# A change to a kernel

A Trainium2 kernel in raw Bass for eight cores. Each change is traced through the code before it is run; then its result is given, and at the end why.

## The inputs

From the reference program:

~~~python
kernel_name = 'mk_seq_preln_d1_jaxref_r8_61cbba'
_drawn_inputs = setup_inputs
def setup_inputs(seed: int=0):
    np.random.seed(seed)
    _w = jnp.asarray
    def _L0_attn_setup():
        import jax, jax.numpy as jnp
        import numpy as np
        B, S, D = (4, 256, 128)
        H, K = (16, 64)
        EPS = 0.001
        key = jax.random.key(seed)
        ks = jax.random.split(key, 11)
        s = 0.02
        return {'x': jax.random.normal(ks[0], (B, S, D), jnp.float32), 'Wq': jax.random.normal(ks[1], (D, H, K), jnp.float32) * s, 'bq': jnp.zeros((H, K), jnp.float32), 'Wk': jax.random.normal(ks[2], (D, H, K), jnp.float32) * s, 'bk': jnp.zeros((H, K), jnp.float32), 'Wv': jax.random.normal(ks[3], (D, H, K), jnp.float32) * s, 'bv': jnp.zeros((H, K), jnp.float32), 'Wo': jax.random.normal(ks[4], (H, K, D), jnp.float32) * s, 'bo': jnp.zeros((D,), jnp.float32), 'gamma': jnp.ones((D,), jnp.float32), 'beta': jnp.zeros((D,), jnp.float32)}
    _L0_attn_in = _L0_attn_setup()
    def _L0_ffn_setup():
        import jax, jax.numpy as jnp
        import numpy as np
        B, S, D = (4, 256, 128)
        EXP = 4
        H = EXP * D
        E = 8
        TOP_K = 2
        key = jax.random.key(seed)
        ks = jax.random.split(key, 8)
        scale1 = 1.0 / np.sqrt(D)
        scale2 = 1.0 / np.sqrt(H)
        x = jax.random.normal(ks[0], (B, S, D), dtype=jnp.float32)
        W1 = jax.random.uniform(ks[1], (E, D, H), jnp.float32, -scale1, scale1)
        b1 = jax.random.uniform(ks[2], (E, H), jnp.float32, -scale1, scale1)
        W2 = jax.random.uniform(ks[3], (E, H, D), jnp.float32, -scale2, scale2)
        b2 = jax.random.uniform(ks[4], (E, D), jnp.float32, -scale2, scale2)
        Wr = jax.random.uniform(ks[5], (D, E), jnp.float32, -scale1, scale1)
        br = jax.random.uniform(ks[6], (E,), jnp.float32, -scale1, scale1)
        return {'input_emb': x, 'W1': W1, 'b1': b1, 'W2': W2, 'b2': b2, 'Wr': Wr, 'br': br}
    _L0_ffn_in = _L0_ffn_setup()
    _d = {'L0_attn_x': _L0_attn_in['x'], 'L0_attn_Wq': _L0_attn_in['Wq'], 'L0_attn_bq': _L0_attn_in['bq'], 'L0_attn_Wk': _L0_attn_in['Wk'], 'L0_attn_bk': _L0_attn_in['bk'], 'L0_attn_Wv': _L0_attn_in['Wv'], 'L0_attn_bv': _L0_attn_in['bv'], 'L0_attn_Wo': _L0_attn_in['Wo'], 'L0_attn_bo': _L0_attn_in['bo'], 'L0_attn_gamma': _L0_attn_in['gamma'], 'L0_attn_beta': _L0_attn_in['beta'], 'L0_ffn_W1': _L0_ffn_in['W1'], 'L0_ffn_b1': _L0_ffn_in['b1'], 'L0_ffn_W2': _L0_ffn_in['W2'], 'L0_ffn_b2': _L0_ffn_in['b2'], 'L0_ffn_Wr': _L0_ffn_in['Wr'], 'L0_ffn_br': _L0_ffn_in['br']}
    _x0 = _d['L0_attn_x']
    _d['L0_attn_x'] = jax.random.normal(jax.random.fold_in(jax.random.key(seed), 1), (4, 1024, 128), dtype=_x0.dtype)
    del _x0
    return _d
def setup_inputs(seed=0):
    import zlib
    import numpy as np
    out = dict(_drawn_inputs(seed))
    spreads = {'L0_attn_bq': (0.0, 0.8),
     'L0_attn_bk': (0.0, 0.8),
     'L0_attn_bv': (0.0, 0.1),
     'L0_attn_bo': (0.0, 0.1),
     'L0_attn_gamma': (1.0, 0.2),
     'L0_attn_beta': (0.0, 0.1)}
    factors = {'L0_attn_Wq': 8.0,
     'L0_attn_Wk': 8.0,
     'L0_attn_Wv': 8.0,
     'L0_ffn_b1': 7.641,
     'L0_ffn_b2': 6.454}
    for name, (base, spread) in spreads.items():
        noise = np.random.default_rng([zlib.crc32(name.encode()), seed]).standard_normal(out[name].shape)
        drawn = base * np.exp(spread * noise) if base else spread * noise
        out[name] = jnp.asarray(drawn.astype(out[name].dtype))
    for name, factor in factors.items():
        out[name] = (out[name] * factor).astype(out[name].dtype)
    return out
~~~

## The kernel

This version passes the check below. Parts that the changes do not touch are left out, as marked.

~~~python
from contextlib import ExitStack
import numpy as np
import concourse.bass as bass
from concourse import mybir
ALU = mybir.AluOpType
ACT = mybir.ActivationFunctionType
AX = mybir.AxisListType
F32 = mybir.dt.float32
F16 = mybir.dt.float16
BF16 = mybir.dt.bfloat16
P = 128
CORES = 8
HEADS, HEAD = 16, 64
HK = HEADS * HEAD
EXPERTS, HIDDEN = 8, 512
PAIRS = HEADS // 2
KEYS, QUERIES = 1024, 512
KT, QT = KEYS // P, QUERIES // P
HALF = QUERIES // 2
HT = HALF // P
FC = HIDDEN // P
UNITS = EXPERTS * FC
ATTN_EPS, LN_EPS = 1e-3, 1e-5
SCALE = HEAD ** -0.5
HEADROOM = 8.0
# ... lines 26 to 28 left out
COLS = DUP0 + 4
G0, BETA0, BO0, BR0 = 0, P, 2 * P, 3 * P
ROWS = BR0 + EXPERTS
WF = 2 * P
SLOTS_STAGE = 4
LATE = 9
STEPS = 8
TOTAL = PAIRS * STEPS
LAG = 3
RING = 4
STACKS = 3
SPLIT = PAIRS - 2
def step_parts(g):
    p, s = divmod(g, STEPS)
    if p < SPLIT:
        return p, s // 4, range(2 * (s % 4), 2 * (s % 4) + 2), 0, QUERIES
    half, r = divmod(g - SPLIT * STEPS, STEPS)
    return SPLIT + r // 4, r // 2 % 2, range(4 * (r % 2), 4 * (r % 2) + 4), half * HALF, HALF
def closes(g):
    return step_parts(g)[2][-1] == KT - 1
CLOSING = [g for g in range(TOTAL) if closes(g)]
CLOSED = {(step_parts(g)[0], step_parts(g)[3] // HALF): n + 1 for n, g in enumerate(CLOSING)}
CLOSE_BANK = [6] * (2 * SPLIT) + [6, 5] * 3 + [6, 4]
FIRST_USE = {}
# ... lines 53 to 56 left out
FIRST = [(0, "k0"), (0, "q"), (0, "k1"), (1, "k0"), (1, "k1"), (1, "q"), (0, "v0")]
FIRST_BANK = [2, 3, 6, 7, 2, 3, 6]
BY_BANK6 = (0, "v1")
BY_POOL = FIRST[2:]
def through_bank7(g):
    p, s = divmod(g, STEPS)
    if p == 0:
        return [("proj", 2, "k0"), ("proj", 0, "v1"), ("rows", 0, 1), ("proj", 2, "k1"), ("proj", 2, "q"),
                ("proj", 1, "v0"), ("rows", 1, 0), ("proj", 1, "v1")][s]
    if p < SPLIT:
        return [("proj", p + 2, "k0"), ("rows", p, 1), ("proj", p + 2, "k1"), ("proj", p + 2, "q"),
                ("ctx", p - 1, 0), ("rows", p + 1, 0), ("proj", p + 1, "v0"), ("proj", p + 1, "v1")][s]
    return {0: ("rows", SPLIT, 1), 2: ("rows", SPLIT + 1, 0), 3: ("proj", SPLIT + 1, "v0"),
            4: ("proj", SPLIT + 1, "v1"), 5: ("rows", SPLIT + 1, 1), 6: ("ctx", SPLIT - 1, 0),
            8: ("ctx", SPLIT, 0), 11: CTX_BEHIND, 16: ("ctx", SPLIT, 1)}.get(g - SPLIT * STEPS)
CTX_BEHIND, LAST_USE = ("ctx", PAIRS - 1, 0), ("ctx", PAIRS - 1, 1)
PROJ = list(FIRST)
USES = [("proj",) + FIRST[3], ("rows", 0, 0)]
for _g in range(TOTAL + LAG):
    _u = through_bank7(_g)
    if _u:
        if _u[1:] != BY_BANK6:
            USES.append(_u)
        if _u[0] == "proj":
            PROJ.append(_u[1:])
USES.append(LAST_USE)
PROJ_AT = {what: i for i, what in enumerate(PROJ)}
LOW_AT = {what: i for i, what in enumerate(what for what in PROJ if what not in BY_POOL)}
ROWS_AT = {what[1:]: i for i, what in enumerate(u for u in USES if u[0] == "rows")}
CTX_AT = {what[1:]: i for i, what in enumerate(u for u in USES if u[0] == "ctx")}
FIRST_MAX, NATURAL_MAX = 8, 6
NATURAL = set(range(NATURAL_MAX)) | set(range(8, 12))
MAX_DONE = [8, 8, 9, 10, 12, 14, 15, 16]
MAX_FASTER = 44
def max_tiles(g):
    def done(i):
        if i < 0:
            return FIRST_MAX
        return MAX_DONE[i] if i < STEPS else min(i + 9 + max(0, min(i - MAX_FASTER, 4)), 8 * PAIRS)
    return range(done(g - 1), done(g))
UNIT, UNIT_BEFORE = {}, {}
_last = {}
def _take(use, unit):
    UNIT[use], UNIT_BEFORE[use] = unit, _last.get(unit)
    _last[unit] = use
for _m in range(FIRST_MAX):
    _take(("max", _m), 2 if _m % 2 == 0 else 0)
for _g in range(TOTAL):
    _units = (0, 2, 1) if any(max_tiles(i) for i in range(_g, TOTAL)) else (0, 1)
    for _u in [("scores", _g)] + [("max", m) for m in max_tiles(_g)]:
        _take(_u, min(_units, key=lambda unit: list(UNIT).index(_last[unit]) if unit in _last else -1))
def scores_first(g):
    return g == 1
def close_first(g):
    return g >= TOTAL - 4
def low_by_vector(g):
    return (STEPS <= g < MAX_FASTER and g % 4 == 3) or g in (53, 55, 56, 58, 60, 61, 63)
def lows_done(g, by_vector):
    return sum(1 for i in range(g + 1) if low_by_vector(i) == by_vector)
LOADS_BEHIND_ROWS = {STEPS - 2: (1, 2), 2 * STEPS - 3: (3, 4), 3 * STEPS - 3: (5, 6), 4 * STEPS - 3: (7, 8)}
LATE_STEP = {min(4 + 6 * i, 50): i for i in range(LATE)}
WARM = 20
WARM_BETWEEN = 3, 2
HLAG = 6
HBUF = 8
SLOTS = 2 * UNITS
LOGITS, LOGITS_SHIFTED, LOGITS_EXP, ROUTING = (2, 29), (3, 30), (4, 32), (6, 34)
ROUTING_REST, ROUTING_T, B2_TERM = (8, 35), (14, UNITS + 14), (16, UNITS + 16)
CONTEXT_LEFT, PAIR_BEFORE_LAST = {2: TOTAL - 2, 3: TOTAL - 1}, 4
LAST_CTX, LAST_OUT, NORM_B, RESIDUAL_B, NORMALISE_B, X2_B = 5, 8, 11, 17, 22, 25
X2_BANK = (3, 7)
HIGH_A, LOW_B, HIGH_C = 0, 32, 64
STACK_ROWS = HIGH_C + EXPERTS
ROUTING_STACK = HLAG + FC, 36
def hidden_low_by_vector(u):
    return u % 4 == 3
def hidden_lows(u, by_vector):
    return sum(1 for i in range(u + 1) if hidden_low_by_vector(i) == by_vector)
def build_program():
    nc = bass.Bass("TRN2", target_bir_lowering=False)
    dram = {}
    for name, shape in (("x", [P, KT, P]), ("w_first", [P, 3, WF]), ("w_rest", [P, 3, HK - WF]),
                        ("cols", [P, COLS]), ("rows", [1, ROWS]), ("wr", [P, EXPERTS]),
                        ("b2", [EXPERTS, P]), ("late", [LATE, P, HK])):
        dram[name] = nc.dram_tensor(name, shape, F32, kind="ExternalInput").ap()
    out = nc.dram_tensor("out", [P, QT, P], F32, kind="ExternalOutput").ap()
    stack = ExitStack()
    with stack:
        def sb(name, shape, dt):
            return stack.enter_context(nc.sbuf_tensor(name, shape, dt))
        def sem(name):
            return stack.enter_context(nc.semaphore(name))
        psum = stack.enter_context(nc.psum_tensor("psum", [P, 8, 512], F32))
        ident, ident16 = sb("ident", [P, P], F32), sb("ident16", [P, P], F16)
        xb = sb("xb", [P, KT, P], F32)
        xn = sb("xn", [P, KT, P], F32)
        xT_hi, xT_lo = sb("xT_hi", [P, KEYS], F16), sb("xT_lo", [P, KEYS], F16)
        cols = sb("cols_sb", [P, COLS], F32)
        rows = sb("rows_sb", [P, ROWS], F32)
        wr_sb, b2_sb = sb("wr_sb", [P, EXPERTS], F32), sb("b2_sb", [STACK_ROWS, P], F32)
        b2_stack = sb("b2_stack", [STACK_ROWS, P], F16)
        neg_half = sb("neg_half", [P, KT], F32)
# ... lines 159 to 171 left out
        rden = sb("rden", [P, 2, QT], F32)
        ctx = sb("ctx", [P, 2, QT, P], F32)
        cT_hi, cT_lo = sb("cT_hi", [P, PAIRS, QUERIES], F16), sb("cT_lo", [P, PAIRS, QUERIES], F16)
        y = sb("y", [P, QT, P], F32)
        st2, mv2 = sb("st2", [P, QT, 6], F32), sb("mv2", [P, 2, QT, 2], F32)
# ... lines 177 to 179 left out
        x2_hi, x2_lo = sb("x2_hi", [P, QUERIES], F16), sb("x2_lo", [P, QUERIES], F16)
        lg, lg2, ex, rest, wsel, rt = (sb(n, [P, QT, EXPERTS], F32)
                                       for n in ("lg", "lg2", "ex", "rest", "wsel", "rt"))
        top, rs = sb("top", [P, QT, 8], F32), sb("rs", [P, 2, QT], F32)
        rt_stack, rT = sb("rt_stack", [P, QT, STACK_ROWS], F16), sb("rT", [STACK_ROWS, QUERIES], F16)
        h32, h_lo = sb("h32", [P, HBUF, HALF], F32), sb("h_lo", [P, HBUF, HALF], F16)
        def high_half(ap):
            return ap.bitcast(BF16).rearrange("p (n two) -> p n two", two=2)[:, :, 1]
        s_x = [sem(f"x_loaded{i}") for i in range(2)]
        s_w0, s_w0r = sem("pair0_kq_weights_loaded"), sem("other_first_weights_loaded")
        s_table = sem("act_table_used")
        s_w1 = [sem(f"rest_of_{n}_weights_loaded") for n in "kqv"]
        s_cols, s_small = sem("bias_cols_loaded"), sem("small_loaded")
        s_late = [sem(f"late_loaded{i}") for i in range(SLOTS_STAGE)]
        s_ident16, s_b2_clear, s_b2_high, s_b2_low = (sem(n) for n in ("ident16_ready", "b2_cleared", "b2_hi_ready",
                                                                       "b2_lo_ready"))
        s_stack_clear, s_rt_high, s_rt_stack = (sem(n) for n in ("routing_stack_cleared", "routing_hi_ready",
                                                                 "routing_stack_ready"))
        s_ident0, s_ident, s_half = sem("ident_cleared"), sem("ident_ready"), sem("neg_half_ready")
        s_ones, s_one = sem("ones_rows_ready"), sem("ones_columns_ready")
        s_var, s_rstd = sem("ln1_variance"), sem("ln1_rstd")
        s_xn = sem("ln1_tile_done")
        s_xT, s_xTh, s_xTl = sem("xT_in_psum"), sem("xT_hi_ready"), sem("xT_lo_ready")
        s_w0h, s_w0l = sem("w0_hi_ready"), sem("w0_lo_ready")
        s_wh, s_whp, s_wl = sem("w_hi_ready"), sem("w_hi_by_gpsimd"), sem("w_lo_ready")
        s_lwh, s_lwl = sem("late_hi_ready"), sem("late_lo_ready")
        s_bo, s_beta = sem("bo_added"), sem("beta_added")
        s_pj, s_phi, s_plo = sem("projected"), sem("projection_hi"), sem("projection_lo")
        s_c32, s_plp = sem("projection_float32"), sem("projection_lo_by_gpsimd")
        s_kq = [sem(f"stacks_placed{b}") for b in range(STACKS)]
        s_lo1 = [sem(f"second_stacks_placed{b}") for b in range(STACKS)]
# ... lines 211 to 216 left out
        s_ct, s_cth, s_ctl = sem("ctx_transposed"), sem("ctx_T_hi"), sem("ctx_T_lo")
        s_wo, s_y = sem("attn_out_ready"), sem("attn_out_read")
        s_v2, s_r2, s_z = sem("ln_variance"), sem("ln_rstd"), sem("gamma_term_done")
        s_x1, s_x2 = sem("x1_ready"), sem("x2_ready")
# ... lines 221 to 225 left out
        s_hlp, s_hlv = sem("hidden_lo_by_gpsimd"), sem("hidden_lo_by_vector")
        s_w2, s_cb = sem("unit_multiplied"), sem("expert_added")
        s_out = [sem(f"out_stored{a}") for a in range(2)]
        s_ch = sem("vector_chain")
        def low_done(what):
            if what in BY_POOL:
                return s_plp, BY_POOL.index(what) + 1
            return s_plo, LOW_AT[what] + 1
        def projection_read(what):
            if what == (0, "k1"):
                return s_c32, 1
            return (s_phi, PROJ_AT[what] + 1) if what in BY_POOL else low_done(what)
        def unit_free(use):
            before = UNIT_BEFORE[use]
            return (s_exp, before[1] + 1) if before[0] == "scores" else (s_red, before[1] + 1)
        def unit_banks(use):
            return psum[:, 2 * UNIT[use]:2 * UNIT[use] + 2, :]
        def chunk32(k):
            return probs[:, 1 + k % 6 // 2, k % 2 * 512:(k % 2 + 1) * 512]
        def bank7_free(use):
            before = USES[USES.index(use) - 1]
            if before[0] == "proj":
                return projection_read(before[1:])
            if before[0] == "rows":
                return s_mr, ROWS_AT[before[1:]] + 1
            return s_ctl, CTX_AT[before[1:]] + 1
        def placed_before(pair):
            return pair // STACKS + 1
        def stacks_placed(pair):
            return s_kq[pair % STACKS], 16 * 8 * placed_before(pair)
        def second_stacks_placed(pair):
            return s_lo1[pair % STACKS], 16 * 2 * placed_before(pair)
        def proj_bank(i):
            if PROJ[i] == BY_BANK6:
                return 6
            return FIRST_BANK[i] if i < len(FIRST) else 7
        WHICH = {"k": 0, "q": 1, "v": 2}
        def ctx_queries(pair, half):
            return slice(0, QUERIES) if pair < SPLIT else slice(HALF * half, HALF * (half + 1))
        FIRST_PART = [(slice(0, 2), slice(P, WF)), (2, slice(0, WF))]
        def pair_bias(pair, piece):
            c = (BQ0 if piece[0] == "q" else BK0) + pair
            return cols[:, c:c + 1]
        def sync_program(sp):
            for i in range(2):
                sp.dma_start(xb[:, QT * i:QT * (i + 1), :], dram["x"][:, QT * i:QT * (i + 1), :]).then_inc(s_x[i], 16)
            sp.dma_start(stage[:, 0:2, 0:P], dram["w_first"][:, 0:2, 0:P]).then_inc(s_w0, 16)
            sp.dma_start(cols[:], dram["cols"]).then_inc(s_cols, 16)
            sp.dma_start(stage[:, 0:2, P:WF], dram["w_first"][:, 0:2, P:WF]).then_inc(s_w0r, 16)
            sp.dma_start(stage[:, 2, 0:WF], dram["w_first"][:, 2, :]).then_inc(s_w0r, 16)
            for n in range(3):
                sp.dma_start(stage[:, n, WF:HK], dram["w_rest"][:, n, :]).then_inc(s_w1[n], 16)
            def load_late(i):
                sp.dma_start(stage[:, (3 + i) % SLOTS_STAGE, :], dram["late"][i]).then_inc(s_late[(3 + i) % SLOTS_STAGE], 16)
            load_late(0)
            sp.dma_start(rows[:], dram["rows"].to_broadcast([P, ROWS])).then_inc(s_small, 16)
            sp.dma_start(wr_sb[:], dram["wr"]).then_inc(s_small, 16)
            sp.wait_ge(s_b2_clear, 1)
            for r in (HIGH_A, LOW_B, HIGH_C):
                sp.dma_start(b2_sb[r:r + EXPERTS, :], dram["b2"]).then_inc(s_small, 16)
            def place_k_high(pair):
                b = pair % STACKS
                sp.wait_ge(s_phi, PROJ_AT[pair, "k1"] + 1)
                for h in range(2):
                    r = slice(h * HEAD, (h + 1) * HEAD)
                    sp.dma_start(k_stack[0:HEAD, b, h, :], k_nat[r, pair % 2, 0, :]).then_inc(s_kq[b], 16)
                    sp.dma_start(k_stack[HEAD:P, b, h, :], k_nat[r, pair % 2, 0, :]).then_inc(s_kq[b], 16)
            def place_k_low(pair):
                b = pair % STACKS
                if pair == 0:
                    sp.wait_ge(*low_done((0, "k0")))
                sp.wait_ge(*low_done((pair, "k1")))
                for h in range(2):
                    sp.dma_start(k_one[0:HEAD, b, h, :],
                                 k_nat[h * HEAD:(h + 1) * HEAD, pair % 2, 1, :]).then_inc(s_lo1[b], 16)
            def place_q_high(pair):
                b = pair % STACKS
                sp.wait_ge(s_phi, PROJ_AT[pair, "q"] + 1)
                for h in range(2):
                    high = q_nat[h * HEAD:(h + 1) * HEAD, pair % 2, 0, :].unsqueeze(1).to_broadcast([HEAD, 2, QUERIES])
                    sp.dma_start(q_both[0:HEAD, b, h, :, :], high).then_inc(s_kq[b], 16)
            def place_q_low(pair):
                b = pair % STACKS
                sp.wait_ge(*low_done((pair, "q")))
                for h in range(2):
                    sp.dma_start(q_stack[HEAD:P, b, h, :],
                                 q_nat[h * HEAD:(h + 1) * HEAD, pair % 2, 1, :]).then_inc(s_kq[b], 16)
# ... lines 313 to 320 left out
            for g in range(TOTAL):
                use = through_bank7(g)
                if use and use[0] == "proj":
                    if use[2] == "k1":
                        if use[1] >= STACKS:
                            sp.wait_ge(s_S, STEPS * (use[1] - STACKS + 1))
                        place_k_high(use[1])
                        place_k_low(use[1])
                    if use[2] == "q" and use[1] >= 2:
                        place_q_high(use[1])
                        place_q_low(use[1])
                if g in LOADS_BEHIND_ROWS:
                    sp.wait_ge(s_row[0], 16 * (use[1] + 1))
                    for i in LOADS_BEHIND_ROWS[g]:
                        if i < SLOTS_STAGE:
                            sp.wait_ge(s_wl, i + 2)
                        else:
                            sp.wait_ge(s_lwl, i - SLOTS_STAGE + 1)
                        load_late(i)
            for a in range(2):
                sp.wait_ge(s_cb, EXPERTS * (a + 1))
                sp.dma_start(out[:, HT * a:HT * (a + 1), :], xb[:, HT * a:HT * (a + 1), :]).then_inc(s_out[a], 16)
            for a in range(2):
                sp.wait_ge(s_out[a], 16)
        def project(pe, what):
            i = PROJ_AT[what]
            pair, piece = what
            bank = proj_bank(i)
            hp = slice(pair * P, (pair + 1) * P)
            n = WHICH[piece[0]]
            wh, wl = w_hi[:, n, hp], w_lo[:, n, hp]
            if piece[0] == "v":
                for t in range(4):
                    c = slice((4 * int(piece[1]) + t) * P, (4 * int(piece[1]) + t + 1) * P)
                    o = psum[:, bank, t * P:(t + 1) * P]
                    pe.matmul(o, xT_hi[:, c], wh, start=True, stop=False)
                    pe.matmul(o, xT_hi[:, c], wl, start=False, stop=False)
                    ins = pe.matmul(o, xT_lo[:, c], wh, start=False, stop=True)
            else:
                c = slice(512, 1024) if piece[:2] == "k1" else slice(0, 512)
                pe.matmul(psum[:, bank, :], wh, xT_hi[:, c], start=True, stop=False)
                if what == (0, "k0"):
                    pe.wait_ge(s_w0l, 1)
                pe.matmul(psum[:, bank, :], wl, xT_hi[:, c], start=False, stop=False)
                if what in ((0, "k0"), (0, "k1")):
                    pe.wait_ge(s_xTl, 1 + int(piece[1]))
                ins = pe.matmul(psum[:, bank, :], wh, xT_lo[:, c], start=False, stop=True)
            ins.then_inc(s_pj, 1)
        def tensor_program(pe):
            pe.wait_ge(s_ident, 1)
            def keep_warm(n):
                for i in range(n):
                    pe.matmul(psum[:, 5, 0:P], ident[:], ident[:], start=True, stop=True)
# ... lines 374 to 380 left out
            def max_tile(m):
# ... lines 382 to 390 left out
                if UNIT_BEFORE["max", m]:
                    pe.wait_ge(*unit_free(("max", m)))
                for i in range(2):
                    ins = pe.matmul(unit_banks(("max", m))[:, i, :], q[:, t * P:(t + 1) * P],
                                    k[:, i * 512:(i + 1) * 512], start=True, stop=True)
                ins.then_inc(s_mx, 1)
            def rows_of_max(pair, h):
                pe.wait_ge(s_red, 8 * pair + 4 * h + 4)
                pe.wait_ge(*bank7_free(("rows", pair, h)))
                pe.transpose(psum[0:QT, 7, 0:P], mcol[:, pair % 2, h, :], ident[:]).then_inc(s_mt, 1)
            def transpose_ctx(pair, half, use):
                pe.wait_ge(s_ctx, CLOSED[pair, half])
                pe.wait_ge(*bank7_free(use))
                for t in range(QT) if pair < SPLIT else range(HT * half, HT * (half + 1)):
                    ins = pe.transpose(psum[:, 7, t * P:(t + 1) * P], ctx[:, pair % 2, t, :], ident[:])
                ins.then_inc(s_ct, 1)
# ... lines 407 to 430 left out
            def third_unit_free(pe):
                pe.wait_ge(s_red, 8 * PAIRS)
                pe.wait_ge(s_exp, 1 + max(g for g in range(TOTAL) if UNIT["scores", g] == 2))
            def context(g):
                pair, h, keys, q0, nq = step_parts(g)
                n = sum(1 for c in CLOSING if c < g)
                bank = CLOSE_BANK[n]
                if keys[0] == 0:
                    if bank == 4:
                        pe.wait_ge(s_y, 1)
                    elif bank in CLOSE_BANK[:n]:
                        pe.wait_ge(s_ctx, 1 + max(i for i in range(n) if CLOSE_BANK[i] == bank))
                    elif bank == 5:
                        third_unit_free(pe)
# ... lines 445 to 450 left out
                if low_by_vector(g):
                    pe.wait_ge(s_lod, lows_done(g, True))
                else:
                    pe.wait_ge(s_lop, lows_done(g, False))
                for i, kt in enumerate(keys):
                    v = v_ext[:, pair % 2, kt, h, :]
# ... lines 457 to 467 left out
            def attn_out(a, pairs):
                if pairs[0] == 0:
# ... lines 470 to 472 left out
                    else:
                        pe.wait_ge(s_ctx, 1 + max(n for n in range(len(CLOSING)) if CLOSE_BANK[n] == 5))
                pe.wait_ge(s_ctl, CTX_AT[pairs[-1], a if pairs[-1] >= SPLIT else 0] + 1)
                for p in pairs:
                    wh, wl = late_hi[:, 0, p * P:(p + 1) * P], late_lo[:, 0, p * P:(p + 1) * P]
# ... lines 478 to 486 left out
            def transpose_x2(a):
                pe.wait_ge(s_x2, a + 1)
                if a == 0:
                    pe.wait_ge(s_exp, TOTAL)
                else:
                    pe.wait_ge(s_ctl, len(CTX_AT))
                for t in range(HT):
                    ins = pe.transpose(psum[:, X2_BANK[a], t * P:(t + 1) * P], x2[:, HT * a + t, :], ident[:])
                ins.then_inc(s_x2t, 1)
            def first_projection(i):
                if i == 0:
                    pe.wait_ge(s_xTh, 1)
                if i == 2:
                    pe.wait_ge(s_xTh, 2)
                if FIRST[i] in ((1, "k0"), (0, "v0")):
                    pe.wait_ge(s_wl, 1 if FIRST[i][0] == 1 else 2)
                if FIRST_BANK[i] in FIRST_BANK[:i]:
                    before = max(j for j in range(i) if FIRST_BANK[j] == FIRST_BANK[i])
                    pe.wait_ge(*projection_read(FIRST[before]))
                project(pe, FIRST[i])
# ... lines 507 to 552 left out
            def logits(a):
                pe.wait_ge(s_x2f, a + 1)
                if a == 0:
                    pe.wait_ge(s_ctx, len(CLOSING) - 1)
                else:
                    pe.wait_ge(s_acc, 1)
                for t in range(HT):
                    c = slice((HT * a + t) * P, (HT * a + t + 1) * P)
                    ins = pe.matmul(psum[:, 6, t * EXPERTS:(t + 1) * EXPERTS], x2T[:, c], wr_sb[:],
                                    start=True, stop=True)
                ins.then_inc(s_lg, 1)
            def transpose_routing(a):
                pe.wait_ge(s_rt_stack, a + 1)
                pe.wait_ge(s_ident16, 1)
                for t in range(HT):
                    ins = pe.transpose(psum[0:STACK_ROWS, 6, t * P // 2:(t + 1) * P // 2].bitcast(F16),
                                       rt_stack[:, HT * a + t, :], ident16[:])
                ins.then_inc(s_rtt, 1)
            def b2_term(a):
                pe.wait_ge(s_rts, a + 1)
                pe.wait_ge(s_b2_low, 1)
                for t in range(HT):
                    ins = pe.matmul(psum[:, 6, t * P:(t + 1) * P], rT[:, (HT * a + t) * P:(HT * a + t + 1) * P],
                                    b2_stack[:], start=True, stop=True)
                ins.then_inc(s_b2, 1)
            def first_product(u):
# ... lines 579 to 584 left out
                if u >= 3:
                    pe.wait_ge(s_h32, u - 2)
                e, c = divmod(s, FC)
                w = slice(e % 2 * HIDDEN + c * P, e % 2 * HIDDEN + (c + 1) * P)
                wh, wl = late_hi[:, 1 + e // 2, w], late_lo[:, 1 + e // 2, w]
                q = slice(a * HALF, (a + 1) * HALF)
                o = psum[:, u % 3, 0:HALF]
                pe.matmul(o, wh, x2_hi[:, q], start=True, stop=False)
                pe.matmul(o, wl, x2_hi[:, q], start=False, stop=False)
                if s == 0:
                    pe.wait_ge(s_x2l, a + 1)
                pe.matmul(o, wh, x2_lo[:, q], start=False, stop=True).then_inc(s_h, 1)
            def second_product(u):
                a, s = divmod(u, UNITS)
                ge, c = divmod(u, FC)
                if c == 0 and ge >= 2:
                    pe.wait_ge(s_cb, ge - 1)
                if u == 0:
                    pe.wait_ge(s_ctx, len(CLOSING))
                    pe.wait_ge(s_x2f, 1)
                if hidden_low_by_vector(u):
                    pe.wait_ge(s_hlv, hidden_lows(u, True))
                else:
                    pe.wait_ge(s_hlp, hidden_lows(u, False))
                w = slice(s % 8 * P, (s % 8 + 1) * P)
                wh, wl = late_hi[:, 5 + s // 8, w], late_lo[:, 5 + s // 8, w]
                hh = high_half(h32[:, u % HBUF, :])
                for t in range(HT):
                    o = psum[:, 3 + ge % 2, t * P:(t + 1) * P]
                    r = slice(t * P, (t + 1) * P)
                    pe.matmul(o, hh[:, r], wh, start=(c == 0 and t == 0), stop=False, skip_group_check=True)
                    pe.matmul(o, hh[:, r], wl, start=False, stop=False, skip_group_check=True)
                    ins = pe.matmul(o, h_lo[:, u % HBUF, r], wh, start=False, stop=(c == FC - 1),
                                    skip_group_check=True)
                ins.then_inc(s_w2, 1)
            for u in range(SLOTS + HLAG):
                if u < SLOTS:
                    first_product(u)
                if u == LOGITS[0]:
                    logits(0)
                if u in CONTEXT_LEFT:
                    context(CONTEXT_LEFT[u])
                if u == PAIR_BEFORE_LAST:
                    attn_out(1, [SPLIT])
                if u == LAST_CTX:
                    transpose_ctx(*LAST_USE[1:], LAST_USE)
                if u == LAST_OUT:
                    attn_out(1, [PAIRS - 1])
                if u == X2_B:
                    transpose_x2(1)
                if u == LOGITS[1]:
# ... lines 636 to 642 left out
        def scalar_program(act):
            act.wait_ge(s_half, 1)
            nc.scalar.activation(rt[:, 0, :], neg_half[:], ACT.Copy).then_inc(s_table, 1)
            def first_weights_high(part):
                n, c = FIRST_PART[part]
                act.wait_ge(s_w0r, 32)
                nc.scalar.activation(w_hi[:, n, c], stage[:, n, c], ACT.Copy).then_inc(s_wh, 1)
            def x_high(i):
                act.wait_ge(s_xT, i + 1)
                nc.scalar.activation(xT_hi[:, i * 512:(i + 1) * 512], psum[:, i, :], ACT.Copy).then_inc(s_xTh, 1)
            def projection_high(what):
# ... lines 654 to 670 left out
                if piece[0] == "v":
                    c = int(piece[1])
                    if pair >= 2:
                        last = max(g for g in range(TOTAL) if step_parts(g)[0] == pair - 2)
                        act.wait_ge(s_pv, last + 1)
                    nc.scalar.activation(v_ext[:, pair % 2, 4 * c:4 * c + 4, :, 0:HEAD],
                                         src.rearrange("p (t h k) -> p t h k", t=4, h=2), ACT.Copy).then_inc(s_phi, 1)
# ... lines 678 to 690 left out
            def rows_of_max(pair, h):
                i = ROWS_AT[pair, h]
                act.wait_ge(s_mt, i + 1)
                if pair >= 2:
                    act.wait_ge(s_row[h], 16 * (pair - 1))
                nc.scalar.activation(mrow[:, pair % 2, h, :], psum[0:QT, 7, 0:P], ACT.Copy,
                                     bias=HEADROOM / SCALE, scale=-1.0).then_inc(s_mr, 1)
                act.wait_ge(s_mr, i + 1)
                act.dma_start(q_max[HEAD:HEAD + 1, pair % STACKS, h, :], mrow[:, pair % 2, h, :]).then_inc(s_row[h], 16)
            def ctx_high(pair, half):
                q = ctx_queries(pair, half)
                act.wait_ge(s_ct, CTX_AT[pair, half] + 1)
                nc.scalar.activation(cT_hi[:, pair, q], psum[:, 7, q], ACT.Identity,
                                     bias=cols[:, BV0 + pair:BV0 + pair + 1]).then_inc(s_cth, 1)
# ... lines 705 to 715 left out
            def read_bank7(use):
                if use and use[0] == "proj":
                    projection_high(use[1:])
                elif use and use[0] == "rows":
                    rows_of_max(use[1], use[2])
                elif use and use[0] == "ctx":
                    ctx_high(use[1], use[2])
            for g in range(TOTAL):
# ... lines 724 to 729 left out
                elif g > 0:
                    act.wait_ge(s_plp, min(2 * g, len(BY_POOL)))
                nc.scalar.activation(probs[:, g % RING, :],
                                     unit_banks(("scores", g)).rearrange("p a b -> p (a b)"),
# ... lines 734 to 740 left out
            def x2_high(a):
                act.wait_ge(s_x2t, a + 1)
                q = slice(a * HALF, (a + 1) * HALF)
                nc.scalar.activation(x2_hi[:, q], psum[:, X2_BANK[a], 0:HALF], ACT.Copy).then_inc(s_x2h, 1)
            def x2_full(a):
                q = slice(a * HALF, (a + 1) * HALF)
                act.wait_ge(s_x2l, a + 1)
                nc.scalar.activation(x2T[:, q], psum[:, X2_BANK[a], 0:HALF], ACT.Copy).then_inc(s_x2f, 1)
            def logits_exp(a):
                act.wait_ge(s_lgr, a + 1)
                tt = slice(HT * a, HT * (a + 1))
                nc.scalar.activation(ex[:, tt, :], lg2[:, tt, :], ACT.Exp).then_inc(s_le, 1)
            def routing_copy(a):
                act.wait_ge(s_rtt, a + 1)
                nc.scalar.activation(rT[:, a * HALF:(a + 1) * HALF], psum[0:STACK_ROWS, 6, 0:HALF // 2].bitcast(F16),
                                     ACT.Copy).then_inc(s_rts, 1)
            x2_high(0)
            ctx_high(SPLIT, 1)
            x2_full(0)
            for u in range(SLOTS):
                act.wait_ge(s_h, u + 1)
                if u >= HBUF:
                    act.wait_ge(s_w2, u - HBUF + 1)
                s = u % UNITS
                nc.scalar.activation(h32[:, u % HBUF, :], psum[:, u % 3, 0:HALF], ACT.Relu,
                                     bias=cols[:, B10 + s:B10 + s + 1]).then_inc(s_h32, 1)
                if u == LOGITS_EXP[0]:
                    logits_exp(0)
                if u == LAST_CTX:
                    ctx_high(*LAST_USE[1:])
                if u == X2_B:
                    x2_high(1)
                    x2_full(1)
                if u == LOGITS_EXP[1]:
                    logits_exp(1)
                if u in ROUTING_T:
                    routing_copy(u // UNITS)
        def gpsimd_program(pool):
            nc.gpsimd.memset(ident[:], 0.0).then_inc(s_ident0, 1)
            nc.gpsimd.memset(neg_half[:], -0.5).then_inc(s_half, 1)
            pool.wait_ge(s_ident0, 1)
            nc.gpsimd.affine_select(out=ident[:], in_=ident[:], compare_op=ALU.not_equal, fill=1.0, base=0,
                                    pattern=[[-1, P]], channel_multiplier=1).then_inc(s_ident, 1)
            pool.wait_ge(s_half, 1)
            pool.wait_ge(s_ident, 1)
# ... lines 786 to 790 left out
            def first_root(i):
                pool.wait_ge(s_var, i + 1)
                tt = slice(QT * i, QT * (i + 1))
                nc.gpsimd.tensor_tensor(rstd[:, tt], var_eps[:, tt], neg_half[:, tt], ALU.pow).then_inc(s_rstd, 1)
            def weights_high(n):
                pool.wait_ge(s_w1[n], 16)
                nc.gpsimd.tensor_copy(w_hi[:, n, WF:HK], stage[:, n, WF:HK]).then_inc(s_whp, 1)
            def first_weights_low(part):
                n, c = FIRST_PART[part]
                pool.wait_ge(s_wh, part + 1)
                nc.gpsimd.tensor_tensor(w_lo[:, n, c], stage[:, n, c], w_hi[:, n, c], ALU.subtract).then_inc(s_wl, 1)
            def weights_low(n):
                c = slice(WF, HK)
                pool.wait_ge(s_whp, 1 + n)
                nc.gpsimd.tensor_tensor(w_lo[:, n, c], stage[:, n, c], w_hi[:, n, c], ALU.subtract).then_inc(s_wl, 1)
# ... lines 806 to 849 left out
            def root(a, which):
                pool.wait_ge(s_v2, 2 * a + which + 1)
                tt = slice(HT * a, HT * (a + 1))
                nc.gpsimd.tensor_tensor(rstd2[:, which, tt], var_eps2[:, which, tt], neg_half[:, tt],
                                        ALU.pow).then_inc(s_r2, 1)
# ... lines 855 to 883 left out
        def vector_program(dve):
            links = [0]
            def link(ins):
                links[0] += 1
                ins.then_inc(s_ch, 1)
                dve.wait_ge(s_ch, links[0])
            def variance(tiles, st_, mv_, ve, eps):
                for t in tiles:
                    ins = nc.vector.bn_aggr(mv_[:, t, :], st_[:, t, :])
                link(ins)
                tt = slice(tiles[0], tiles[-1] + 1)
                return nc.vector.tensor_scalar(ve[:, tt], mv_[:, tt, 1], eps, None, ALU.add)
# ... lines 896 to 898 left out
            def statistics(i):
                tiles = range(QT * i, QT * (i + 1))
                dve.wait_ge(s_x[i], 16)
                for t in tiles:
                    ins = nc.vector.bn_stats(st[:, t, :], xb[:, t, :])
                link(ins)
                variance(tiles, st, mv, var_eps, LN_EPS).then_inc(s_var, 1)
            def normalise(i):
                dve.wait_ge(s_rstd, i + 1)
                for t in range(QT * i, QT * (i + 1)):
                    nc.vector.tensor_scalar(xn[:, t, :], xb[:, t, :], mv[:, t, 0:1], rstd[:, t:t + 1],
                                            ALU.subtract, ALU.mult).then_inc(s_xn, 1)
            def x_low(i):
                dve.wait_ge(s_xTh, i + 1)
                c = slice(i * 512, (i + 1) * 512)
                nc.vector.tensor_tensor(xT_lo[:, c], psum[:, i, :], xT_hi[:, c], ALU.subtract).then_inc(s_xTl, 1)
# ... lines 915 to 933 left out
            def reduce_tile(m):
                pair, h, t = m // 8, m // 4 % 2, m % 4
                dve.wait_ge(s_mx, m + 1)
                if t == 0 and pair >= 2:
                    dve.wait_ge(s_mt, ROWS_AT[pair - 2, h] + 1)
                nc.vector.reduce_max(mcol[:, pair % 2, h, t:t + 1], unit_banks(("max", m)), AX.XY).then_inc(s_red, 1)
            def ctx_low(pair, half):
                q = ctx_queries(pair, half)
                dve.wait_ge(s_cth, CTX_AT[pair, half] + 1)
                nc.vector.scalar_tensor_tensor(cT_lo[:, pair, q], psum[:, 7, q], cols[:, BV0 + pair:BV0 + pair + 1],
                                               cT_hi[:, pair, q], ALU.add, ALU.subtract).then_inc(s_ctl, 1)
# ... lines 945 to 958 left out
            def probs_low(g):
                dve.wait_ge(s_exp, g + 1)
                p = probs[:, g % RING, :]
                nc.vector.tensor_tensor(probs_lo[:, g % RING, :], p, high_half(p), ALU.subtract).then_inc(s_lod, 1)
# ... lines 963 to 996 left out
            def attn_norm(a):
# ... lines 998 to 1000 left out
                nc.vector.tensor_tensor(y[:, tt, :], psum[:, 4 + a, 0:HALF].rearrange("p (t d) -> p t d", t=HT),
                                        xn[:, tt, :], ALU.add).then_inc(s_y, 1)
                dve.wait_ge(s_y, a + 1)
                for t in range(HT * a, HT * (a + 1)):
                    ins = nc.vector.bn_stats(st2[:, t, :], y[:, t, :])
# ... lines 1006 to 1025 left out
            def normalise2(a):
                dve.wait_ge(s_r2, 2 * a + 2)
                for t in range(HT * a, HT * (a + 1)):
                    ins = nc.vector.tensor_scalar(x2[:, t, :], xb[:, t, :], mv2[:, 1, t, 0:1], rstd2[:, 1, t:t + 1],
                                                  ALU.subtract, ALU.mult)
                ins.then_inc(s_x2, 1)
            def x2_low(a):
                dve.wait_ge(s_x2h, a + 1)
                q = slice(a * HALF, (a + 1) * HALF)
                nc.vector.tensor_tensor(x2_lo[:, q], psum[:, X2_BANK[a], 0:HALF], x2_hi[:, q],
                                        ALU.subtract).then_inc(s_x2l, 1)
            def shift_logits(a):
                tt = slice(HT * a, HT * (a + 1))
                dve.wait_ge(s_lg, a + 1)
                link(nc.vector.tensor_tensor(lg[:, tt, :],
                                             psum[:, 6, 0:HT * EXPERTS].rearrange("p (t e) -> p t e", t=HT),
                                             rows[:, BR0:BR0 + EXPERTS].unsqueeze(1).to_broadcast([P, HT, EXPERTS]),
                                             ALU.add))
                link(nc.vector.reduce_max(rs[:, 0, tt], lg[:, tt, :], AX.X))
                nc.vector.tensor_tensor(lg2[:, tt, :], lg[:, tt, :],
                                        rs[:, 0, tt].unsqueeze(2).to_broadcast([P, HT, EXPERTS]),
                                        ALU.subtract).then_inc(s_lgr, 1)
            def routing(a):
                tiles = range(HT * a, HT * (a + 1))
                dve.wait_ge(s_le, a + 1)
                for t in tiles:
                    ins = nc.vector.max(top[:, t, :], ex[:, t, :])
                link(ins)
# ... lines 1054 to 1067 left out
            def routing_stack(a):
                tt = slice(HT * a, HT * (a + 1))
                dve.wait_ge(s_stack_clear, 1)
                dve.wait_ge(s_rt, a + 1)
                high = rt_stack[:, tt, HIGH_A:HIGH_A + EXPERTS]
                nc.vector.tensor_copy(rt_stack[:, tt, HIGH_C:HIGH_C + EXPERTS], rt[:, tt, :])
                nc.vector.tensor_copy(high, rt[:, tt, :]).then_inc(s_rt_high, 1)
                dve.wait_ge(s_rt_high, a + 1)
                nc.vector.tensor_tensor(rt_stack[:, tt, LOW_B:LOW_B + EXPERTS], rt[:, tt, :], high,
                                        ALU.subtract).then_inc(s_rt_stack, 1)
            def add_b2(a):
                tt = slice(HT * a, HT * (a + 1))
                dve.wait_ge(s_b2, a + 1)
                dve.wait_ge(s_cb, EXPERTS * a + 2)
                nc.vector.tensor_tensor(xb[:, tt, :], psum[:, 6, 0:HALF].rearrange("p (t d) -> p t d", t=HT),
                                        xb[:, tt, :], ALU.add).then_inc(s_acc, 1)
            def add_expert(ge):
                a, e = divmod(ge, EXPERTS)
                dve.wait_ge(s_w2, FC * (ge + 1))
                if ge > 0:
                    dve.wait_ge(s_cb, ge)
                if e == 0:
                    dve.wait_ge(s_rt, a + 1)
                if e == 2:
                    dve.wait_ge(s_acc, a + 1)
                for t in range(HT):
                    q = HT * a + t
                    ins = nc.vector.scalar_tensor_tensor(xb[:, q, :], psum[:, 3 + ge % 2, t * P:(t + 1) * P],
                                                         rt[:, q, e:e + 1], xb[:, q, :], ALU.mult, ALU.add)
                ins.then_inc(s_cb, 1)
            def hidden_low(u):
                dve.wait_ge(s_h32, u + 1)
                h = h32[:, u % HBUF, :]
                nc.vector.tensor_tensor(h_lo[:, u % HBUF, :], h, high_half(h), ALU.subtract).then_inc(s_hlv, 1)
            for g in range(TOTAL):
                attention_step(g)
                if g == TOTAL - 5:
                    attn_norm(0)
                if g == TOTAL - 3:
                    residual(0)
            x2_low(0)
            close_context(TOTAL - LAG)
            ctx_low(SPLIT, 1)
            probs_low(TOTAL - 1)
            for u in range(SLOTS + HLAG + 1):
                if u >= 1 and u - 1 < SLOTS and hidden_low_by_vector(u - 1):
                    hidden_low(u - 1)
                if u >= HLAG + FC and (u - HLAG) % FC == 0:
                    add_expert((u - HLAG) // FC - 1)
                if u in ROUTING_STACK:
                    routing_stack(u // UNITS)
                if u == LOGITS_SHIFTED[0]:
                    shift_logits(0)
                if u - 1 in CONTEXT_LEFT and closes(CONTEXT_LEFT[u - 1]):
                    close_context(CONTEXT_LEFT[u - 1])
                if u == LAST_CTX + 1:
# ... lines 1124 to 1146 left out
            def _(sp):
                sync_program(sp)
            @block.scalar
            def _(act):
                scalar_program(act)
            @block.gpsimd
            def _(pool):
                gpsimd_program(pool)
            @block.tensor
            def _(pe):
                tensor_program(pe)
            @block.vector
            def _(dve):
                vector_program(dve)
    return nc
def kernel(L0_attn_x, L0_attn_Wq, L0_attn_bq, L0_attn_Wk, L0_attn_bk, L0_attn_Wv, L0_attn_bv, L0_attn_Wo,
# ... lines 1163 to 1165 left out
    def columns(b):
        return np.asarray(b).reshape(-1, P).T
# ... lines 1168 to 1171 left out
    twice = [np.tile(np.asarray(b)[h], 2)[:, None] for b in (L0_attn_bk, L0_attn_bq) for h in range(2)]
# ... lines 1173 to 1189 left out
~~~

## The check

Each version is built for the chip and then run in the instruction-level simulator with its race detector on. The run must end, and the outputs must be finite and agree with the reference within bounds. A version can fail by a data race, a semaphore race, a deadlock, NaN or inf, wrong values, a read of memory that it has not written, or a refusal by the build. The simulator fills memory that was never written with NaN and refuses most reads of bytes that still belong to an earlier tile. The race detector takes semaphore waits and drains, with what follows from them, as order. Queue order serves between TensorE's matmuls and transposes, except in the row-tile case below; on another engine it does not order a compute instruction's write after an earlier compute instruction's read, whatever the distance. It also counts as data races, when nothing orders them, two engines on one PSUM bank and 32-partition quadrant, reads included; two matmuls from different row tiles of one tiling mode into one bank and quadrant; and two Pool instructions in which different Q7 cores both read or both write the same 16 partitions, the cores being counted from each operand's start partition. A wait on an engine's compute instruction covers its earlier compute instructions. Most reads of SBUF or PSUM bytes last written under another tensor's name are refused, padding included.

## Change 1, to the kernel above

~~~diff
--- before.py
+++ after.py
@@ -68,7 +68,7 @@
                 ("ctx", p - 1, 0), ("rows", p + 1, 0), ("proj", p + 1, "v0"), ("proj", p + 1, "v1")][s]
     return {0: ("rows", SPLIT, 1), 2: ("rows", SPLIT + 1, 0), 3: ("proj", SPLIT + 1, "v0"),
             4: ("proj", SPLIT + 1, "v1"), 5: ("rows", SPLIT + 1, 1), 6: ("ctx", SPLIT - 1, 0),
-            8: ("ctx", SPLIT, 0), 11: CTX_BEHIND, 16: ("ctx", SPLIT, 1)}.get(g - SPLIT * STEPS)
+            9: ("ctx", SPLIT, 0), 11: CTX_BEHIND, 16: ("ctx", SPLIT, 1)}.get(g - SPLIT * STEPS)
 CTX_BEHIND, LAST_USE = ("ctx", PAIRS - 1, 0), ("ctx", PAIRS - 1, 1)
 PROJ = list(FIRST)
 USES = [("proj",) + FIRST[3], ("rows", 0, 0)]
@@ -92,7 +92,7 @@
     def done(i):
         if i < 0:
             return FIRST_MAX
-        return MAX_DONE[i] if i < STEPS else min(i + 9 + max(0, min(i - MAX_FASTER, 4)), 8 * PAIRS)
+        return MAX_DONE[i] if i < STEPS else min(i + 9 + max(0, min(i - MAX_FASTER + 1, 5)), 8 * PAIRS)
     return range(done(g - 1), done(g))
 UNIT, UNIT_BEFORE = {}, {}
 _last = {}
@@ -129,7 +129,7 @@
 STACK_ROWS = HIGH_C + EXPERTS
 ROUTING_STACK = HLAG + FC, 36
 def hidden_low_by_vector(u):
-    return u % 4 == 3
+    return u % 4 == 3 and u not in (11, 15)
 def hidden_lows(u, by_vector):
     return sum(1 for i in range(u + 1) if hidden_low_by_vector(i) == by_vector)
 def build_program():
@@ -195,6 +195,7 @@
                                                                        "b2_lo_ready"))
         s_stack_clear, s_rt_high, s_rt_stack = (sem(n) for n in ("routing_stack_cleared", "routing_hi_ready",
                                                                  "routing_stack_ready"))
+        s_w2_first, s_last = sem("last_product_first_tile"), sem("last_expert_added")
         s_ident0, s_ident, s_half = sem("ident_cleared"), sem("ident_ready"), sem("neg_half_ready")
         s_ones, s_one = sem("ones_rows_ready"), sem("ones_columns_ready")
         s_var, s_rstd = sem("ln1_variance"), sem("ln1_rstd")
@@ -269,6 +270,7 @@
         def sync_program(sp):
             for i in range(2):
                 sp.dma_start(xb[:, QT * i:QT * (i + 1), :], dram["x"][:, QT * i:QT * (i + 1), :]).then_inc(s_x[i], 16)
+            sp.wait_ge(s_x[0], 16)
             sp.dma_start(stage[:, 0:2, 0:P], dram["w_first"][:, 0:2, 0:P]).then_inc(s_w0, 16)
             sp.dma_start(cols[:], dram["cols"]).then_inc(s_cols, 16)
             sp.dma_start(stage[:, 0:2, P:WF], dram["w_first"][:, 0:2, P:WF]).then_inc(s_w0r, 16)
@@ -338,7 +340,10 @@
                             sp.wait_ge(s_lwl, i - SLOTS_STAGE + 1)
                         load_late(i)
             for a in range(2):
-                sp.wait_ge(s_cb, EXPERTS * (a + 1))
+                if a == 0:
+                    sp.wait_ge(s_cb, EXPERTS)
+                else:
+                    sp.wait_ge(s_last, HT)
                 sp.dma_start(out[:, HT * a:HT * (a + 1), :], xb[:, HT * a:HT * (a + 1), :]).then_inc(s_out[a], 16)
             for a in range(2):
                 sp.wait_ge(s_out[a], 16)
@@ -616,6 +621,8 @@
                     pe.matmul(o, hh[:, r], wl, start=False, stop=False, skip_group_check=True)
                     ins = pe.matmul(o, h_lo[:, u % HBUF, r], wh, start=False, stop=(c == FC - 1),
                                     skip_group_check=True)
+                    if u == SLOTS - 1 and t == 0:
+                        ins.then_inc(s_w2_first, 1)
                 ins.then_inc(s_w2, 1)
             for u in range(SLOTS + HLAG):
                 if u < SLOTS:
@@ -770,6 +777,7 @@
                     ctx_high(*LAST_USE[1:])
                 if u == X2_B:
                     x2_high(1)
+                if u == X2_B + 1:
                     x2_full(1)
                 if u == LOGITS_EXP[1]:
                     logits_exp(1)
@@ -1083,7 +1091,9 @@
                                         xb[:, tt, :], ALU.add).then_inc(s_acc, 1)
             def add_expert(ge):
                 a, e = divmod(ge, EXPERTS)
-                dve.wait_ge(s_w2, FC * (ge + 1))
+                last = ge == 2 * EXPERTS - 1
+                if not last:
+                    dve.wait_ge(s_w2, FC * (ge + 1))
                 if ge > 0:
                     dve.wait_ge(s_cb, ge)
                 if e == 0:
@@ -1092,9 +1102,14 @@
                     dve.wait_ge(s_acc, a + 1)
                 for t in range(HT):
                     q = HT * a + t
+                    if last:
+                        dve.wait_ge(*((s_w2_first, 1) if t == 0 else (s_w2, FC * (ge + 1))))
                     ins = nc.vector.scalar_tensor_tensor(xb[:, q, :], psum[:, 3 + ge % 2, t * P:(t + 1) * P],
                                                          rt[:, q, e:e + 1], xb[:, q, :], ALU.mult, ALU.add)
-                ins.then_inc(s_cb, 1)
+                    if last:
+                        ins.then_inc(s_last, 1)
+                if not last:
+                    ins.then_inc(s_cb, 1)
             def hidden_low(u):
                 dve.wait_ge(s_h32, u + 1)
                 h = h32[:, u % HBUF, :]
~~~

### Trace

1. Hunks, in order.
 - `through_bank7`: `("ctx", SPLIT, 0)` goes from offset 8 to 9, so g=56 becomes 57 (bank 7, `USES`).
 - `max_tiles`: `min(i - MAX_FASTER + 1, 5)`, which alters the tile counts from i=44 and the `UNIT` map.
 - `hidden_low_by_vector`: u=11 and 15 leave VectorE (`s_hlv`/`s_hlp`, `h_lo`).
 - New semaphores `s_w2_first`, `s_last`.
 - `sync_program`: a wait on `s_x[0]` at 16; the second output store waits on `s_last` at HT instead of `s_cb` at 16.
 - `second_product`: at u=63, t=0, `s_w2_first` is incremented.
 - `scalar_program`: `x2_full(1)` moves from u=25 to u=26.
 - `add_expert`: ge=15 waits per tile and increments `s_last` per tile instead of `s_cb`.

2. The ctx move. SPLIT=6, STEPS=8, so the use now sits at g=57. Between the old and new places the offset table has no key 9 and the next is 11, so the order in `USES` is the same: `("ctx",5,0)`, `("ctx",6,0)`, `("ctx",7,0)`, `("ctx",6,1)`. `CTX_AT` and `bank7_free` keep their values. `transpose_ctx` waits on `s_ctx` at `CLOSED[6,0]`; that pair's half 0 closes at g=51, well before. Whether an `attn_out(0, ...)` call sits at g=56 or 57 in the tensor queue is in left-out lines; no verdict rests on it.

3. The max tiles. Old counts at i=43,44,45,46,48 are 52, 53, 55, 57, 61; new counts are 52, 54, 56, 58, 62, and i=50 gives min(64,64)=64. The ranges stay contiguous, and no tile is skipped. Tile 56, the first of pair 7, is taken at i=46 in both versions. Does `rows_of_max(6,1)` at g=48 find its reductions? It needs `s_red` at 8·6+4+4=56, which now has its tiles issued by i=45. The unit map is recomputed, and `max_tile`, `unit_free` and `third_unit_free` read it through `UNIT_BEFORE` and `UNIT`, so the waits follow the new map. This closes by `if UNIT_BEFORE["max", m]: pe.wait_ge(*unit_free(("max", m)))`. The scores side is partly left out.

4. Hidden lows. `hidden_lows(11, False)` now counts u=0,1,2,4,5,6,8,9,10,11 = 10, and the tensor engine waits on `s_hlp` at 10 for u=11. The vector loop skips 11 and 15 through the same function; u=19 then waits on `s_hlv` at 3 (3, 7, 19), which matches the vector engine's third increment. The Pool side's loop is left out. Slot reuse of `h32` is still held by `act.wait_ge(s_w2, u - HBUF + 1)`, since `s_w2` for unit u follows the low half's read.

5. `sync_program`'s first new wait: `s_x[0]` reaches 16 from the DMA issued just above on the same queue, with no dependency on later work. It can only delay.

6. `x2_full(1)` at u=26. It waits on `s_x2l` at 2, which comes from `x2_low(1)` after `x2_high(1)` at u=25. Between them the scalar engine waits on `s_h` at 27, from `first_product(26)`. The tensor engine reaches that product without `s_x2f`; `logits(1)` is at u=29 and waits on `s_x2f` at 2. Does unit 26 need unit 25's later work? `first_product(26)` waits on `s_h32` at 24, and unit 24's activation precedes. The printed waits form no cycle. Bank 7 is read by the scalar engine after the vector engine's read, ordered by `s_x2l`.

7. The counts of `s_cb`. It now stops at 15. Readers: `second_product` at `ge - 1` ≤ 14, `add_b2` at 10 for a=1, `add_expert` at ge ≤ 15, the sync queue at 8. All are reachable. `s_last` gets one increment for each of HT=HALF/P=256/128=2 tiles, and the store waits on 2, so both tiles of `xb` are done. `s_w2_first` gets one increment and has one wait at 1. No hang and no ambiguous wait follows from these.

8. The last product. UNITS=32, SLOTS=64, so u=63 has a=1, s=31, ge=15, c=3. The output is `psum[:, 3 + ge % 2, t * P:(t + 1) * P]`: 3+1 = bank 4, columns 0:128 for t=0 and 128:256 for t=1, in all 128 partitions. The queue runs three matmuls for t=0, the third raising `s_w2_first`, then three matmuls for t=1, the third raising `s_w2` to 64.

9. The reader. `add_expert(15)` at t=0 waits on `s_cb` at 15 and then on `(s_w2_first, 1)`. It then reads `psum[:, 4, 0:128]` with `scalar_tensor_tensor` on the vector engine. Question: can the t=1 matmuls be writing bank 4 at that moment? They stand behind the increment in the tensor queue, with no wait between the t=0 and t=1 matmuls at u=63. Nothing makes them wait on the vector read, and the vector read's wait covers only matmuls up to t=0's third. The wait on `(s_w2, 64)` comes in the t=1 trip, after the t=0 read is issued.

10. Do the disjoint columns save it? Columns 0:128 and 128:256 are bytes 0–511 and 512–1023 of one 2 KiB bank, same four quadrants. The Trainium skill's PSUM page says that a TensorE write and a VectorE read in one bank and quadrant collide even at disjoint columns, that the hardware does not arbitrate, and that guarding goes by bank × quadrant, not address. The check counts the pair as a data race too. The removed whole-group wait, `dve.wait_ge(s_w2, FC * (ge + 1))` = 64, had kept them apart by ordering all six matmuls before the first read.

11. Might another wait order the pair? For ge=15 the `e == 0` and `e == 2` waits do not apply (e=7), and `s_cb` at 15 is the vector engine's own earlier work. No path leads from the t=1 matmuls to the t=0 read or back. The race stands on every schedule.

12. Weighing. The other hunks close on the printed lines, apart from left-out callers. The certain fault is that the t=0 read of bank 4 in `add_expert(15)` is unordered with unit 63's t=1 matmuls into bank 4. The values would be right if the chip ignored the collision, but the race detector should report it, so a data race in PSUM is the forecast.

Verdict before the run: it fails with a data race (chance of passing: 3 in 100).

### Result

The version failed with a data race.

~~~text
PsumBankConflict: PSUM bank conflict (core 0): DVE READ(psum) and the earlier PE WRITE(psum) both use PSUM bank 4, partitions 0-31, and nothing orders them: the earlier instruction is PE instruction #3017 and engine DVE is only synchronized with PE instructions through #3014.
Prior Instruction I-4749 :  PE Matmult out=[dt.float32@psum_set+2176:[[4096, 128], [1, 128]]] in=[dt.float16@late_hi_set+9088:[[9216, 128], [1, 128]], dt.float16@h_lo_set+1920:[[2048, 128], [1, 128]]] start_tensor_calc=False stop_tensor_calc=True tile_size=(128, 128) tile_position=(0, 0)  update:S[unit_multiplied]++1
Current Instruction I-5382 : DVE TensorScalarPtr out=[dt.float32@xb_set+256:[[1024, 128], [1, 128]]] in=[dt.float32@psum_set+2048:[[4096, 128], [1, 128]], dt.float32@rt_set+23:[[32, 128], [1, 1]], dt.float32@xb_set+256:[[1024, 128], [1, 128]]] op0=AluOpType.mult reverse0=False op1=AluOpType.add reverse1=False apply_transpose=False is_tensor_scalar_addr=False is_scalar_tensor_tensor=True is_tensor_tensor_scan=False negate_second_output=False  update:S[last_expert_added]++1
~~~

## Trying a fix

Steps 9 and 10 found it: PE #3017 writes `psum_set+2176`, bank 4 column 128, while I-5382 reads `psum_set+2048`, covered only through #3014. The early read needs the other tile in another bank; bank 7's readers finish before unit 60.

~~~diff
--- before.py
+++ after.py
@@ -126,4 +126,6 @@
 LAST_CTX, LAST_OUT, NORM_B, RESIDUAL_B, NORMALISE_B, X2_B = 5, 8, 11, 17, 22, 25
 X2_BANK = (3, 7)
+def product_bank(ge, t):
+    return 7 if ge == 2 * EXPERTS - 1 and t > 0 else 3 + ge % 2
 HIGH_A, LOW_B, HIGH_C = 0, 32, 64
 STACK_ROWS = HIGH_C + EXPERTS
@@ -616,7 +618,8 @@
                 hh = high_half(h32[:, u % HBUF, :])
                 for t in range(HT):
-                    o = psum[:, 3 + ge % 2, t * P:(t + 1) * P]
+                    o = psum[:, product_bank(ge, t), t * P:(t + 1) * P]
+                    opens = c == 0 and (t == 0 or product_bank(ge, t) != product_bank(ge, 0))
                     r = slice(t * P, (t + 1) * P)
-                    pe.matmul(o, hh[:, r], wh, start=(c == 0 and t == 0), stop=False, skip_group_check=True)
+                    pe.matmul(o, hh[:, r], wh, start=opens, stop=False, skip_group_check=True)
                     pe.matmul(o, hh[:, r], wl, start=False, stop=False, skip_group_check=True)
                     ins = pe.matmul(o, h_lo[:, u % HBUF, r], wh, start=False, stop=(c == FC - 1),
@@ -1105,5 +1108,5 @@
                     if last:
                         dve.wait_ge(*((s_w2_first, 1) if t == 0 else (s_w2, FC * (ge + 1))))
-                    ins = nc.vector.scalar_tensor_tensor(xb[:, q, :], psum[:, 3 + ge % 2, t * P:(t + 1) * P],
+                    ins = nc.vector.scalar_tensor_tensor(xb[:, q, :], psum[:, product_bank(ge, t), t * P:(t + 1) * P],
                                                          rt[:, q, e:e + 1], xb[:, q, :], ALU.mult, ALU.add)
                     if last:
~~~

Bank 4 gets no write after `s_w2_first`, so the early read is safe. In bank 7 the first matmul of unit 60 starts its own group. `logits(1)` waits on `s_x2f` at 2 and the last group on `s_cb` at 14, covering the ScalarE and VectorE reads of bank 7. Counts stay unchanged. The remaining risk is a late use of bank 7 in left-out lines, which looks unlikely. Chance of passing: 92 in 100.

The patched version passed the check.

The pass confirms that with the second tile in bank 7 the first tile's early read meets no conflict, and that the counts, values and left-out callers hold in the simulator; the patched version was not run on a chip. The patch cures the fault and keeps the per-tile wait, giving up only spare columns of bank 7. That no left-out line uses that bank late was a guess until the run. No other printed line reads or writes bank 7 from unit 60 on.

## Why change 1 failed

PSUM is guarded by bank and quadrant, not by address, as the Trainium skill's PSUM page states. Before the change the wait for `s_w2` at 64 ahead of both tiles kept the pair apart. On a chip, by that page, an overlap of the two would raise a collision error and could give wrong values (not run).

The trace in hindsight. The forecast was right. Steps 8 to 11 decided it.

Step 6 sets unit 24's activation beside the wait for `s_h32` at 24. The increment which that wait needs is unit 23's, since units count from 0; unit 24's activation also precedes, and the absence of a cycle holds.

Steps 2, 3, 4 and 6 leaned partly on left-out callers. The patched version passed with those hunks unchanged, which settles them together, in the simulator only. No second fault showed.

To carry over. When a wait for a whole accumulation group is split into per-tile waits, check whether the tiles share a PSUM bank and quadrant: an early read of one tile can collide with matmuls still writing another, even at disjoint columns.
